# A change to a kernel

A Trainium2 kernel in raw Bass. Each change is traced through the code before it is run; then its result is given, and at the end why.

## The inputs

The reference program's inputs, by name, type and shape:

~~~text
r_dense: float32 [512, 128]
ids: int32 [512, 26]
tbl_0: float32 [12500, 128]
tbl_1: float32 [125000, 128]
tbl_2: float32 [1250, 128]
tbl_3: float32 [12500, 128]
tbl_4: float32 [1000, 128]
tbl_5: float32 [1000, 128]
tbl_6: float32 [1000, 128]
tbl_7: float32 [12500, 128]
tbl_8: float32 [12500, 128]
tbl_9: float32 [1250, 128]
tbl_10: float32 [12500, 128]
tbl_11: float32 [1250, 128]
tbl_12: float32 [1000, 128]
tbl_13: float32 [1250, 128]
tbl_14: float32 [1250, 128]
tbl_15: float32 [1250, 128]
tbl_16: float32 [1000, 128]
tbl_17: float32 [12500, 128]
tbl_18: float32 [1250, 128]
tbl_19: float32 [12500, 128]
tbl_20: float32 [12500, 128]
tbl_21: float32 [1250, 128]
tbl_22: float32 [1250, 128]
tbl_23: float32 [1000, 128]
tbl_24: float32 [1250, 128]
tbl_25: float32 [1250, 128]
W_top1: float32 [479, 512]
b_top1: float32 [512]
W_top2: float32 [512, 256]
b_top2: float32 [256]
W_top3: float32 [256, 1]
~~~

## The kernel

This version passes the check below.

~~~python
from contextlib import ExitStack
import concourse.bass as bass
from concourse import mybir
P = 128
BATCH = 512
TILES = BATCH // P
D = 128
SIZES = [12500, 125000, 1250, 12500, 1000, 1000, 1000, 12500, 12500, 1250, 12500, 1250, 1000, 1250, 1250, 1250, 1000,
         12500, 1250, 12500, 12500, 1250, 1250, 1000, 1250, 1250]
FIELDS = len(SIZES)
PLACES = FIELDS + 1
PAD = 32
SAMPLES = 4
Q = P // SAMPLES
H1 = 512
H2 = 256
ONEHOT = [4, 5, 6, 12, 16, 23]
OH_ROWS = 125
OH_CHUNKS = SIZES[ONEHOT[0]] // OH_ROWS
K_OH = len(ONEHOT)
ROW_TILES = 3
TABLES = 3
GATHERED = [f for f in range(FIELDS) if f not in ONEHOT]
PLACE_FIELDS = ONEHOT + GATHERED
CHUNKS = -(-FIELDS // 4)
EARLY = 4
FIRST = 1 + K_OH
BOUNDS = sorted({PLACES, 1 + 4 * EARLY, *range(FIRST, 1 + 4 * EARLY, 4), *range(1 + 4 * EARLY, PLACES, 4)})
GROUPS = [(a, b - a) for a, b in zip(BOUNDS, BOUNDS[1:])]
EARLY_GROUPS = sum(a < 1 + 4 * EARLY for a, _ in GROUPS)
HALVES = 4
QH = Q // HALVES
def stars(g, c0, c1):
    return c0, min(c1, (FIELDS - 1 - g) // 4 + 1)
def timeline():
    steps = [("dense", 0, 0)]
    for i in range(K_OH):
        steps.append(("onehot", 0, i))
    for t in range(TILES):
        last = t == TILES - 1
        before = []
        if t:
            before = [("gram", t - 1, (h, 0, CHUNKS)) for h in range(HALVES)]
            before += [("layer1", t - 1, (0, CHUNKS)), ("layer2", t - 1, 0)]
        for g in range(len(GROUPS)):
            steps.append(("rows", t, g))
            share = -(-len(before) // (EARLY_GROUPS - g)) if g < EARLY_GROUPS else 0
            steps += before[:share] if last else before[:-(-len(before) // (len(GROUPS) - g))]
            before = before[share:] if last else before[-(-len(before) // (len(GROUPS) - g)):]
            if last and g == EARLY_GROUPS - 1:
                before = []
                steps += [("gram", t, (h, 0, EARLY)) for h in range(HALVES)]
                steps.append(("layer1", t, (0, EARLY)))
    t = TILES - 1
    steps += [("gram", t, (h, EARLY, CHUNKS)) for h in range(HALVES)]
    steps += [("layer1", t, (EARLY, CHUNKS)), ("layer2", t, 0)]
    return steps
STEPS = timeline()
ACT_SAMPLES = 1
def dlrm_tower(nc, dense, ids, ids_oh, tbls, w1, w2, b2, w3, out):
    f32, f32r, i32 = mybir.dt.float32, mybir.dt.float32r, mybir.dt.int32
    ALU, ACT = mybir.AluOpType, mybir.ActivationFunctionType
    with ExitStack() as ctx:
        def sb(name, shape, dt=f32):
            return ctx.enter_context(nc.sbuf_tensor(name, shape, dt))
        def sem(name):
            return ctx.enter_context(nc.semaphore(name))
        idx = sb("idx", [P, TILES, FIELDS], i32)
        dense_sb = sb("dense_sb", [P, TILES, D])
        rows = sb("rows", [P, ROW_TILES, len(GATHERED), D])
        XT = sb("XT", [P, BATCH, PAD])
        XT_early = sb("XT_early", [P, P, PAD])
        Zt = sb("Zt", [P, CHUNKS, BATCH])
        w1_sb = sb("w1_sb", [P, CHUNKS + 1, H1])
        w2_sb = sb("w2_sb", [P, H1 // P, H2])
        b2_sb = sb("b2_sb", [P, H2])
        w3_sb = sb("w3_sb", [P, H2])
        ident = sb("ident", [P, P])
        h1 = sb("h1", [P, H1])
        h1T = sb("h1T", [P, H1 // P, P])
        h2 = sb("h2", [P, H2])
        h2w = sb("h2w", [P, H2])
        y = sb("y", [P, TILES])
        ids_bc = sb("ids_bc", [OH_ROWS, K_OH, BATCH], i32)
        rownum_i = sb("rownum_i", [OH_ROWS, OH_CHUNKS], i32)
        rownum = sb("rownum", [OH_ROWS, OH_CHUNKS])
        table = sb("table", [OH_ROWS, TABLES, OH_CHUNKS * D])
        t_hi = sb("t_hi", [OH_ROWS, 2, OH_CHUNKS * D], f32r)
        t_lo = sb("t_lo", [OH_ROWS, 2, OH_CHUNKS * D], f32r)
        hot = sb("hot", [OH_ROWS, 4, BATCH], f32r)
        tp = ctx.enter_context(nc.psum_tensor("tp", [P, 2, BATCH], f32))
        gr = ctx.enter_context(nc.psum_tensor("gr", [P, 2, QH, SAMPLES, PAD], f32))
        l1 = ctx.enter_context(nc.psum_tensor("l1", [P, H1], f32))
        l2 = ctx.enter_context(nc.psum_tensor("l2", [P, 2 * H2], f32))
        idx_in, dense_in, ids_in, w1_in, w2_in = (sem(n) for n in ("idx_in", "dense_in", "ids_in", "w1_in", "w2_in"))
        table_in = [sem(f"table_in{i}") for i in range(K_OH)]
        rows_in = [[sem(f"rows_in{t}_{g}") for g in range(len(GROUPS))] for t in range(TILES)]
        ident_zero, ident_ready, xt_ready, zt_ready = (sem(n) for n in ("ident_zero", "ident_ready", "xt_ready", "zt_ready"))
        iota_ready, rownum_ready = sem("iota_ready"), sem("rownum_ready")
        hi_ready, lo_ready, hot_ready, hot_used = (sem(n) for n in ("hi_ready", "lo_ready", "hot_ready", "hot_used"))
        early_zero, early_ready = sem("early_zero"), sem("early_ready")
        tp_full, tp_empty = sem("tp_full"), sem("tp_empty")
        gram_full, gram_dve, gram_act = sem("gram_full"), sem("gram_dve"), sem("gram_act")
        l1_full, h1_ready, l2_full, h2_sum, h2_ready, y_ready = (
            sem(n) for n in ("l1_full", "h1_ready", "l2_full", "h2_sum", "h2_ready", "y_ready"))
        y_out = sem("y_out")
        block = ctx.enter_context(nc.Block())
        @block.sync
        def _(sp):
            sp.dma_start(idx[:], ids.rearrange("(t p) f -> p t f", p=P)).then_inc(idx_in, 16)
            sp.dma_start(ids_bc[:], ids_oh.rearrange("(o k) b -> o k b", o=1).broadcast_to((OH_ROWS, K_OH, BATCH))
                         ).then_inc(ids_in, 16)
            for i, f in enumerate(ONEHOT):
                if i >= TABLES:
                    sp.wait_ge(lo_ready, i - TABLES + 1)
                sp.dma_start(table[:, i % TABLES, :], tbls[f].rearrange("(p c) d -> p (c d)", c=OH_CHUNKS)
                             ).then_inc(table_in[i], 16)
                if i == 0:
                    sp.dma_start(dense_sb[:], dense.rearrange("(t p) d -> p t d", p=P)).then_inc(dense_in, 16)
                if i == K_OH - 1:
                    sp.dma_start(w1_sb[:], w1).then_inc(w1_in, 16)
            sp.dma_start(w2_sb[:], w2.rearrange("(j p) k -> p j k", p=P)).then_inc(w2_in, 16)
            sp.dma_start(b2_sb[:], b2.rearrange("(o k) -> o k", o=1).broadcast_to((P, H2))).then_inc(w2_in, 16)
            sp.dma_start(w3_sb[:], w3.rearrange("k o -> o k").broadcast_to((P, H2))).then_inc(w2_in, 16)
            y_rows = out.rearrange("(t p) o -> p (t o)", p=P)
            for t in range(TILES):
                sp.wait_ge(y_ready, t + 1)
                with nc.allow_non_contiguous_dma(reason="one value per sample"):
                    sp.dma_start(y_rows[:, t:t + 1], y[:, t:t + 1]).then_inc(y_out, 16)
            sp.wait_ge(y_out, 16 * TILES)
        @block.gpsimd
        def _(pool):
            nc.gpsimd.memset(ident[:], 0.0).then_inc(ident_zero, 1)
            nc.gpsimd.iota(rownum_i[:], pattern=[[1, OH_CHUNKS]], base=0,
                           channel_multiplier=OH_CHUNKS).then_inc(iota_ready, 1)
            pool.wait_ge(ident_zero, 1)
            nc.gpsimd.affine_select(out=ident[:], in_=ident[:], compare_op=ALU.not_equal, fill=1.0, base=0,
                                    pattern=[[-1, P]], channel_multiplier=1).then_inc(ident_ready, 1)
            pool.wait_ge(idx_in, 16)
            for t in range(TILES):
                if t >= ROW_TILES:
                    pool.wait_ge(tp_full, 1 + len(GROUPS) * (t - ROW_TILES + 1))
                for g, (a, n) in enumerate(GROUPS):
                    for place in range(a, a + n):
                        f = PLACE_FIELDS[place - 1]
                        nc.gpsimd.indirect_dma_start(
                            rows[:, t % ROW_TILES, place - FIRST, :], None, tbls[f],
                            bass.IndirectOffsetOnAxis(ap=idx[:, t, f:f + 1], axis=0)).then_inc(rows_in[t][g], 16)
        @block.tensor
        def _(pe):
            banks, halves, hots = 0, 0, 0
            pe.wait_ge(ident_ready, 1)
            for kind, t, i in STEPS:
                if kind in ("dense", "rows", "onehot", "layer2"):
                    bank = banks % 2
                    if banks >= 2 and kind != "layer2":
                        pe.wait_ge(tp_empty, banks - 1)
                if kind == "dense":
                    pe.wait_ge(dense_in, 16)
                    for j in range(TILES):
                        last = nc.tensor.transpose(tp[:, bank, j * P:(j + 1) * P], dense_sb[:, j, :], ident[:])
                    last.then_inc(tp_full, 1)
                    banks += 1
                elif kind == "rows":
                    a, n = GROUPS[i]
                    pe.wait_ge(rows_in[t][i], 16 * n)
                    for j in range(n):
                        last = nc.tensor.transpose(tp[:, bank, j * P:(j + 1) * P], rows[:, t % ROW_TILES, a + j - FIRST, :],
                                                   ident[:])
                    last.then_inc(tp_full, 1)
                    banks += 1
                elif kind == "onehot":
                    pe.wait_ge(hi_ready, i + 1)
                    pe.wait_ge(lo_ready, i + 1)
                    for c in range(OH_CHUNKS):
                        hots += 1
                        pe.wait_ge(hot_ready, hots)
                        for part in (t_hi, t_lo):
                            last = nc.tensor.matmul(tp[:, bank, :], part[:, i % 2, c * D:(c + 1) * D],
                                                    hot[:, (hots - 1) % 4, :], start=c == 0 and part is t_hi,
                                                    stop=c == OH_CHUNKS - 1 and part is t_lo)
                        last.then_inc(hot_used, 1)
                    banks += 1
                elif kind == "gram":
                    h, c0, c1 = i
                    m0, m1 = 1 + 4 * c0, min(PLACES, 1 + 4 * c1)
                    pe.wait_ge(tp_empty, banks)
                    if c1 < CHUNKS:
                        pe.wait_ge(early_ready, EARLY_GROUPS + 1)
                    if halves == 0:
                        pe.wait_ge(xt_ready, 1)
                    if halves >= 2:
                        pe.wait_ge(gram_dve, halves - 1)
                        pe.wait_ge(gram_act, halves - 1)
                    xt = XT_early[:] if c1 < CHUNKS else XT[:, t * P:(t + 1) * P, :]
                    for q in range(QH):
                        b = SAMPLES * (h * QH + q)
                        last = nc.tensor.matmul(gr[:, halves % 2, q, :, m0 - 1:m1 - 1],
                                                xt[:, b:b + SAMPLES, :].rearrange("d s n -> d (s n)"),
                                                xt[:, b:b + SAMPLES, m0:m1], start=True, stop=True)
                    last.then_inc(gram_full, 1)
                    halves += 1
                elif kind == "layer1":
                    c0, c1 = i
                    if t == 0:
                        pe.wait_ge(w1_in, 16)
                    if c0 == 0:
                        if t:
                            pe.wait_ge(h1_ready, t)
                        nc.tensor.matmul(l1[:], XT[:, t * P:(t + 1) * P, 0],
                                         w1_sb[:, CHUNKS, :], start=True, stop=False)
                    pe.wait_ge(gram_dve, halves)
                    pe.wait_ge(gram_act, halves)
                    for c in range(c0, c1):
                        last = nc.tensor.matmul(l1[:], Zt[:, c, t * P:(t + 1) * P], w1_sb[:, c, :],
                                                start=False, stop=c == CHUNKS - 1)
                    if c1 == CHUNKS:
                        last.then_inc(l1_full, 1)
                elif kind == "layer2":
                    pe.wait_ge(h1_ready, t + 1)
                    pe.wait_ge(tp_empty, banks - 1)
                    for j in range(H1 // P):
                        last = nc.tensor.transpose(tp[:, bank, j * P:(j + 1) * P], h1[:, j * P:(j + 1) * P],
                                                   ident[:])
                    last.then_inc(tp_full, 1)
                    banks += 1
                    if t == 0:
                        pe.wait_ge(w2_in, 48)
                    if t:
                        pe.wait_ge(h2_sum, t)
                    pe.wait_ge(tp_empty, banks)
                    for j in range(H1 // P):
                        last = nc.tensor.matmul(l2[:, 0:H2], h1T[:, j, :], w2_sb[:, j, :], start=j == 0,
                                                stop=j == H1 // P - 1)
                    last.then_inc(l2_full, 1)
        def copy_gram(engine_copy, t, h, half, samples, c0, c1):
            for s in samples:
                for g in range(4):
                    a, b = stars(g, c0, c1)
                    blocks = gr[32 * s:32 * s + PLACES, half, :, s, :].rearrange("p q (c g) -> p q c g", g=4)
                    at = t * P + h * QH * SAMPLES + s
                    to = Zt[32 * g:32 * g + PLACES, a:b, at:at + (QH - 1) * SAMPLES + 1:SAMPLES]
                    last = engine_copy(to.rearrange("p c q -> p q c"),
                                       blocks[:, :, a:b, g])
            return last
        @block.scalar
        def _(act):
            banks, transposed, halves = 0, 0, 0
            act.wait_ge(zt_ready, 1)
            for kind, t, i in STEPS:
                if kind == "onehot":
                    act.wait_ge(table_in[i], 16)
                    if i >= 2:
                        act.wait_ge(hot_used, OH_CHUNKS * (i - 1))
                    nc.scalar.copy(t_hi[:, i % 2, :], table[:, i % TABLES, :]).then_inc(hi_ready, 1)
                    act.wait_ge(hot_used, OH_CHUNKS * (i + 1))
                    nc.scalar.copy(XT[:, :, 1 + i],
                                   tp[:, banks % 2, :]).then_inc(tp_empty, 1)
                    banks += 1
                elif kind == "gram":
                    h, c0, c1 = i
                    act.wait_ge(gram_full, halves + 1)
                    copy_gram(nc.scalar.copy, t, h, halves % 2, range(SAMPLES - ACT_SAMPLES, SAMPLES), c0,
                              c1).then_inc(gram_act, 1)
                    halves += 1
                elif kind in ("dense", "rows", "layer2"):
                    transposed += 1
                    act.wait_ge(tp_full, transposed)
                    if kind == "dense":
                        act.wait_ge(xt_ready, 1)
                        nc.scalar.copy(XT[:, :, 0],
                                       tp[:, banks % 2, :]).then_inc(tp_empty, 1)
                    elif kind == "rows":
                        a, n = GROUPS[i]
                        if t == TILES - 1 and i < EARLY_GROUPS:
                            nc.scalar.copy(
                                XT_early[:, :, a:a + n],
                                tp[:, banks % 2, 0:n * P].rearrange("p (n b) -> p b n", n=n)).then_inc(early_ready, 1)
                        nc.scalar.copy(
                            XT[:, t * P:(t + 1) * P, a:a + n],
                            tp[:, banks % 2, 0:n * P].rearrange("p (n b) -> p b n", n=n)).then_inc(tp_empty, 1)
                    else:
                        nc.scalar.copy(h1T[:].rearrange("p j b -> p (j b)"), tp[:, banks % 2, :]).then_inc(tp_empty, 1)
                    banks += 1
        @block.vector
        def _(dve):
            banks, halves, hots = 0, 0, 0
            nc.vector.memset(XT_early[:], 0.0).then_inc(early_zero, 1)
            dve.wait_ge(early_zero, 1)
            nc.vector.memset(XT[:, :, PLACES:PAD], 0.0).then_inc(xt_ready, 1)
            dve.wait_ge(iota_ready, 1)
            nc.vector.tensor_copy(rownum[:], rownum_i[:]).then_inc(rownum_ready, 1)
            dve.wait_ge(rownum_ready, 1)
            nc.vector.memset(Zt[:], 1.0).then_inc(zt_ready, 1)
            dve.wait_ge(zt_ready, 1)
            dve.wait_ge(ids_in, 16)
            for kind, t, i in STEPS:
                if kind == "rows" and t == TILES - 1 and i == 0:
                    dve.wait_ge(tp_empty, banks)
                    nc.vector.tensor_copy(XT_early[:, :, 0:FIRST],
                                          XT[:, t * P:(t + 1) * P, 0:FIRST]).then_inc(early_ready, 1)
                if kind in ("dense", "onehot"):
                    banks += 1
                if kind == "onehot":
                    for c in range(OH_CHUNKS):
                        if hots >= 4:
                            dve.wait_ge(hot_used, hots - 3)
                        if c == 1:
                            dve.wait_ge(hi_ready, i + 1)
                            nc.vector.tensor_tensor(t_lo[:, i % 2, :], table[:, i % TABLES, :], t_hi[:, i % 2, :].bitcast(f32),
                                                    ALU.subtract).then_inc(lo_ready, 1)
                        nc.vector.tensor_scalar(hot[:, hots % 4, :], ids_bc[:, i, :], rownum[:, c:c + 1], None,
                                                ALU.is_equal).then_inc(hot_ready, 1)
                        hots += 1
                elif kind == "gram":
                    h, c0, c1 = i
                    dve.wait_ge(gram_full, halves + 1)
                    copy_gram(nc.vector.tensor_copy, t, h, halves % 2, range(SAMPLES - ACT_SAMPLES), c0,
                              c1).then_inc(gram_dve, 1)
                    halves += 1
                elif kind == "layer1" and i[1] == CHUNKS:
                    dve.wait_ge(l1_full, t + 1)
                    if t:
                        dve.wait_ge(l2_full, t)
                    nc.vector.tensor_scalar(h1[:], l1[:], 0.0, None, ALU.max).then_inc(h1_ready, 1)
                elif kind == "layer2":
                    dve.wait_ge(l2_full, t + 1)
                    if t == 0:
                        dve.wait_ge(w2_in, 48)
                    else:
                        dve.wait_ge(y_ready, t)
                    nc.vector.tensor_tensor(h2[:], l2[:, 0:H2], b2_sb[:], ALU.add).then_inc(h2_sum, 1)
                    dve.wait_ge(h2_sum, t + 1)
                    nc.vector.scalar_tensor_tensor(out=h2w[:], in0=h2[:], scalar=0.0, in1=w3_sb[:], op0=ALU.max,
                                                   op1=ALU.mult, accum_out=y[:, t:t + 1]).then_inc(y_ready, 1)
def kernel(**inputs):
    import numpy as np
    import concourse.bacc as bacc
    from concourse import mybir as mb
    from concourse.bass_utils import run_bass_kernel_spmd as run
    nc = bacc.Bacc("TRN2", target_bir_lowering=False, num_devices=1)
    place_of = {0: 0, **{f + 1: 1 + i for i, f in enumerate(PLACE_FIELDS)}}
    top1 = np.asarray(inputs["W_top1"])
    w1 = np.zeros((P, CHUNKS + 1, H1), top1.dtype)
    row = 0
    for n in range(PLACES):
        for m in range(n + 1, PLACES):
            a, b = sorted((place_of[n], place_of[m]))
            w1[32 * ((b - 1) % 4) + a, (b - 1) // 4] = top1[row]
            row += 1
    w1[PLACES, 0] = np.asarray(inputs["b_top1"])
    w1[:, CHUNKS] = top1[row:]
    ids = np.asarray(inputs["ids"])
    arrays = {"dense": inputs["r_dense"], "ids": ids, "ids_oh": ids[:, ONEHOT].T, "w1": w1, "w2": inputs["W_top2"],
              "b2": inputs["b_top2"], "w3": inputs["W_top3"]}
    arrays.update({f"tbl_{f}": inputs[f"tbl_{f}"] for f in range(FIELDS)})
    arrays = {n: np.ascontiguousarray(a) for n, a in arrays.items()}
    aps = {n: nc.dram_tensor(n, a.shape, mb.dt.from_np(a.dtype), kind="ExternalInput").ap() for n, a in arrays.items()}
    out = nc.dram_tensor("y_out_dram", (BATCH, 1), mb.dt.float32, kind="ExternalOutput").ap()
    dlrm_tower(nc, aps["dense"], aps["ids"], aps["ids_oh"], [aps[f"tbl_{f}"] for f in range(FIELDS)], aps["w1"],
               aps["w2"], aps["b2"], aps["w3"], out)
    r = run(nc, [arrays], core_ids=[0])
    return r.results[0]["y_out_dram"]
~~~

## The check

Each version is built for the chip and then run in the instruction-level simulator with its race detector on. The run must end, and the outputs must be finite and agree with the reference within bounds. A version can fail by a data race, a semaphore race, a deadlock, NaN or inf, wrong values, a read of memory that it has not written, or a refusal by the build. The simulator fills memory that was never written with NaN and refuses most reads of bytes that still belong to an earlier tile.

## Change 1, to the kernel above

~~~diff
--- before.py
+++ after.py
@@ -18,7 +18,7 @@
 OH_ROWS = 125
 OH_CHUNKS = SIZES[ONEHOT[0]] // OH_ROWS
 K_OH = len(ONEHOT)
-ROW_TILES = 3
+ROW_TILES = 2
 TABLES = 3
 GATHERED = [f for f in range(FIELDS) if f not in ONEHOT]
 PLACE_FIELDS = ONEHOT + GATHERED
@@ -36,27 +36,29 @@
     steps = [("dense", 0, 0)]
     for i in range(K_OH):
         steps.append(("onehot", 0, i))
-    for t in range(TILES):
-        last = t == TILES - 1
-        before = []
-        if t:
-            before = [("gram", t - 1, (h, 0, CHUNKS)) for h in range(HALVES)]
-            before += [("layer1", t - 1, (0, CHUNKS)), ("layer2", t - 1, 0)]
-        for g in range(len(GROUPS)):
-            steps.append(("rows", t, g))
-            share = -(-len(before) // (EARLY_GROUPS - g)) if g < EARLY_GROUPS else 0
-            steps += before[:share] if last else before[:-(-len(before) // (len(GROUPS) - g))]
-            before = before[share:] if last else before[-(-len(before) // (len(GROUPS) - g)):]
-            if last and g == EARLY_GROUPS - 1:
-                before = []
-                steps += [("gram", t, (h, 0, EARLY)) for h in range(HALVES)]
-                steps.append(("layer1", t, (0, EARLY)))
+        if i >= K_OH // 2:
+            steps.append(("rows", 0, i - K_OH // 2))
+    steps += [("rows", 0, g) for g in range(K_OH - K_OH // 2, len(GROUPS))]
+    for t in range(1, TILES):
+        c0 = EARLY if t - 1 in SPLIT else 0
+        early = t in SPLIT
+        grams = [("gram", t - 1, (h, c0, CHUNKS)) for h in range(HALVES)]
+        steps += [("rows", t, 0), *grams[:2], ("rows", t, 1), *grams[2:], ("rows", t, 2)]
+        steps.append(("layer1", t - 1, (c0, CHUNKS)))
+        steps += [("gram", t, (h, 0, EARLY)) for h in range(HALVES)] if early else []
+        steps += [("rows", t, 3), ("turn", t - 1, 0)]
+        steps += [("layer1", t, (0, EARLY))] if early else []
+        steps += [("rows", t, g) for g in range(4, len(GROUPS) - 1)]
+        steps += [("layer2", t - 1, 0), ("rows", t, len(GROUPS) - 1)]
     t = TILES - 1
     steps += [("gram", t, (h, EARLY, CHUNKS)) for h in range(HALVES)]
-    steps += [("layer1", t, (EARLY, CHUNKS)), ("layer2", t, 0)]
+    steps += [("layer1", t, (EARLY, CHUNKS)), ("turn", t, 0), ("layer2", t, 0)]
     return steps
+SPLIT = [2, 3]
 STEPS = timeline()
-ACT_SAMPLES = 1
+ACT_SAMPLES = 2
+def transposes(step):
+    return sum(kind in ("dense", "rows", "turn") for kind, _, _ in STEPS[:STEPS.index(step) + 1])
 def dlrm_tower(nc, dense, ids, ids_oh, tbls, w1, w2, b2, w3, out):
     f32, f32r, i32 = mybir.dt.float32, mybir.dt.float32r, mybir.dt.int32
     ALU, ACT = mybir.AluOpType, mybir.ActivationFunctionType
@@ -69,7 +71,7 @@
         dense_sb = sb("dense_sb", [P, TILES, D])
         rows = sb("rows", [P, ROW_TILES, len(GATHERED), D])
         XT = sb("XT", [P, BATCH, PAD])
-        XT_early = sb("XT_early", [P, P, PAD])
+        XT_early = sb("XT_early", [P, len(SPLIT), P, PAD])
         Zt = sb("Zt", [P, CHUNKS, BATCH])
         w1_sb = sb("w1_sb", [P, CHUNKS + 1, H1])
         w2_sb = sb("w2_sb", [P, H1 // P, H2])
@@ -81,7 +83,7 @@
         h2 = sb("h2", [P, H2])
         h2w = sb("h2w", [P, H2])
         y = sb("y", [P, TILES])
-        ids_bc = sb("ids_bc", [OH_ROWS, K_OH, BATCH], i32)
+        ids_bc = sb("ids_bc", [OH_ROWS, TABLES, BATCH], i32)
         rownum_i = sb("rownum_i", [OH_ROWS, OH_CHUNKS], i32)
         rownum = sb("rownum", [OH_ROWS, OH_CHUNKS])
         table = sb("table", [OH_ROWS, TABLES, OH_CHUNKS * D])
@@ -92,7 +94,8 @@
         gr = ctx.enter_context(nc.psum_tensor("gr", [P, 2, QH, SAMPLES, PAD], f32))
         l1 = ctx.enter_context(nc.psum_tensor("l1", [P, H1], f32))
         l2 = ctx.enter_context(nc.psum_tensor("l2", [P, 2 * H2], f32))
-        idx_in, dense_in, ids_in, w1_in, w2_in = (sem(n) for n in ("idx_in", "dense_in", "ids_in", "w1_in", "w2_in"))
+        idx_in, dense_in, w1_in, w2_in = (sem(n) for n in ("idx_in", "dense_in", "w1_in", "w2_in"))
+        ids_in = [sem(f"ids_in{i}") for i in range(K_OH)]
         table_in = [sem(f"table_in{i}") for i in range(K_OH)]
         rows_in = [[sem(f"rows_in{t}_{g}") for g in range(len(GROUPS))] for t in range(TILES)]
         ident_zero, ident_ready, xt_ready, zt_ready = (sem(n) for n in ("ident_zero", "ident_ready", "xt_ready", "zt_ready"))
@@ -108,13 +111,15 @@
         @block.sync
         def _(sp):
             sp.dma_start(idx[:], ids.rearrange("(t p) f -> p t f", p=P)).then_inc(idx_in, 16)
-            sp.dma_start(ids_bc[:], ids_oh.rearrange("(o k) b -> o k b", o=1).broadcast_to((OH_ROWS, K_OH, BATCH))
-                         ).then_inc(ids_in, 16)
             for i, f in enumerate(ONEHOT):
                 if i >= TABLES:
                     sp.wait_ge(lo_ready, i - TABLES + 1)
                 sp.dma_start(table[:, i % TABLES, :], tbls[f].rearrange("(p c) d -> p (c d)", c=OH_CHUNKS)
                              ).then_inc(table_in[i], 16)
+                if i >= TABLES:
+                    sp.wait_ge(hot_used, OH_CHUNKS * (i - TABLES + 1))
+                sp.dma_start(ids_bc[:, i % TABLES, :], ids_oh[i:i + 1, :].broadcast_to((OH_ROWS, BATCH))
+                             ).then_inc(ids_in[i], 16)
                 if i == 0:
                     sp.dma_start(dense_sb[:], dense.rearrange("(t p) d -> p t d", p=P)).then_inc(dense_in, 16)
                 if i == K_OH - 1:
@@ -139,7 +144,7 @@
             pool.wait_ge(idx_in, 16)
             for t in range(TILES):
                 if t >= ROW_TILES:
-                    pool.wait_ge(tp_full, 1 + len(GROUPS) * (t - ROW_TILES + 1))
+                    pool.wait_ge(tp_full, transposes(("rows", t - ROW_TILES, len(GROUPS) - 1)))
                 for g, (a, n) in enumerate(GROUPS):
                     for place in range(a, a + n):
                         f = PLACE_FIELDS[place - 1]
@@ -151,9 +156,9 @@
             banks, halves, hots = 0, 0, 0
             pe.wait_ge(ident_ready, 1)
             for kind, t, i in STEPS:
-                if kind in ("dense", "rows", "onehot", "layer2"):
+                if kind in ("dense", "rows", "onehot", "turn"):
                     bank = banks % 2
-                    if banks >= 2 and kind != "layer2":
+                    if banks >= 2:
                         pe.wait_ge(tp_empty, banks - 1)
                 if kind == "dense":
                     pe.wait_ge(dense_in, 16)
@@ -186,13 +191,14 @@
                     m0, m1 = 1 + 4 * c0, min(PLACES, 1 + 4 * c1)
                     pe.wait_ge(tp_empty, banks)
                     if c1 < CHUNKS:
-                        pe.wait_ge(early_ready, EARLY_GROUPS + 1)
+                        pe.wait_ge(early_zero, 1)
+                        pe.wait_ge(early_ready, (EARLY_GROUPS + 1) * (SPLIT.index(t) + 1))
                     if halves == 0:
                         pe.wait_ge(xt_ready, 1)
                     if halves >= 2:
                         pe.wait_ge(gram_dve, halves - 1)
                         pe.wait_ge(gram_act, halves - 1)
-                    xt = XT_early[:] if c1 < CHUNKS else XT[:, t * P:(t + 1) * P, :]
+                    xt = XT_early[:, SPLIT.index(t), :, :] if c1 < CHUNKS else XT[:, t * P:(t + 1) * P, :]
                     for q in range(QH):
                         b = SAMPLES * (h * QH + q)
                         last = nc.tensor.matmul(gr[:, halves % 2, q, :, m0 - 1:m1 - 1],
@@ -216,14 +222,14 @@
                                                 start=False, stop=c == CHUNKS - 1)
                     if c1 == CHUNKS:
                         last.then_inc(l1_full, 1)
-                elif kind == "layer2":
+                elif kind == "turn":
                     pe.wait_ge(h1_ready, t + 1)
-                    pe.wait_ge(tp_empty, banks - 1)
                     for j in range(H1 // P):
                         last = nc.tensor.transpose(tp[:, bank, j * P:(j + 1) * P], h1[:, j * P:(j + 1) * P],
                                                    ident[:])
                     last.then_inc(tp_full, 1)
                     banks += 1
+                elif kind == "layer2":
                     if t == 0:
                         pe.wait_ge(w2_in, 48)
                     if t:
@@ -246,35 +252,38 @@
         @block.scalar
         def _(act):
             banks, transposed, halves = 0, 0, 0
-            act.wait_ge(zt_ready, 1)
+            act.wait_ge(table_in[0], 16)
+            nc.scalar.copy(t_hi[:, 0, :], table[:, 0, :]).then_inc(hi_ready, 1)
             for kind, t, i in STEPS:
                 if kind == "onehot":
-                    act.wait_ge(table_in[i], 16)
-                    if i >= 2:
-                        act.wait_ge(hot_used, OH_CHUNKS * (i - 1))
-                    nc.scalar.copy(t_hi[:, i % 2, :], table[:, i % TABLES, :]).then_inc(hi_ready, 1)
+                    if i + 1 < K_OH:
+                        act.wait_ge(table_in[i + 1], 16)
+                        if i:
+                            act.wait_ge(hot_used, OH_CHUNKS * i)
+                        nc.scalar.copy(t_hi[:, (i + 1) % 2, :], table[:, (i + 1) % TABLES, :]).then_inc(hi_ready, 1)
                     act.wait_ge(hot_used, OH_CHUNKS * (i + 1))
                     nc.scalar.copy(XT[:, :, 1 + i],
                                    tp[:, banks % 2, :]).then_inc(tp_empty, 1)
                     banks += 1
                 elif kind == "gram":
                     h, c0, c1 = i
+                    if halves == 0:
+                        act.wait_ge(zt_ready, 1)
                     act.wait_ge(gram_full, halves + 1)
                     copy_gram(nc.scalar.copy, t, h, halves % 2, range(SAMPLES - ACT_SAMPLES, SAMPLES), c0,
                               c1).then_inc(gram_act, 1)
                     halves += 1
-                elif kind in ("dense", "rows", "layer2"):
+                elif kind in ("dense", "rows", "turn"):
                     transposed += 1
                     act.wait_ge(tp_full, transposed)
                     if kind == "dense":
-                        act.wait_ge(xt_ready, 1)
                         nc.scalar.copy(XT[:, :, 0],
                                        tp[:, banks % 2, :]).then_inc(tp_empty, 1)
                     elif kind == "rows":
                         a, n = GROUPS[i]
-                        if t == TILES - 1 and i < EARLY_GROUPS:
+                        if t in SPLIT and i < EARLY_GROUPS:
                             nc.scalar.copy(
-                                XT_early[:, :, a:a + n],
+                                XT_early[:, SPLIT.index(t), :, a:a + n],
                                 tp[:, banks % 2, 0:n * P].rearrange("p (n b) -> p b n", n=n)).then_inc(early_ready, 1)
                         nc.scalar.copy(
                             XT[:, t * P:(t + 1) * P, a:a + n],
@@ -285,23 +294,19 @@
         @block.vector
         def _(dve):
             banks, halves, hots = 0, 0, 0
-            nc.vector.memset(XT_early[:], 0.0).then_inc(early_zero, 1)
-            dve.wait_ge(early_zero, 1)
-            nc.vector.memset(XT[:, :, PLACES:PAD], 0.0).then_inc(xt_ready, 1)
             dve.wait_ge(iota_ready, 1)
             nc.vector.tensor_copy(rownum[:], rownum_i[:]).then_inc(rownum_ready, 1)
             dve.wait_ge(rownum_ready, 1)
-            nc.vector.memset(Zt[:], 1.0).then_inc(zt_ready, 1)
-            dve.wait_ge(zt_ready, 1)
-            dve.wait_ge(ids_in, 16)
             for kind, t, i in STEPS:
-                if kind == "rows" and t == TILES - 1 and i == 0:
-                    dve.wait_ge(tp_empty, banks)
-                    nc.vector.tensor_copy(XT_early[:, :, 0:FIRST],
+                if kind == "rows" and t in SPLIT and i == 0:
+                    dve.wait_ge(tp_empty, looked_up)
+                    nc.vector.tensor_copy(XT_early[:, SPLIT.index(t), :, 0:FIRST],
                                           XT[:, t * P:(t + 1) * P, 0:FIRST]).then_inc(early_ready, 1)
-                if kind in ("dense", "onehot"):
+                if kind in ("dense", "rows", "onehot", "turn"):
                     banks += 1
                 if kind == "onehot":
+                    looked_up = banks
+                    dve.wait_ge(ids_in[i], 16)
                     for c in range(OH_CHUNKS):
                         if hots >= 4:
                             dve.wait_ge(hot_used, hots - 3)
@@ -309,11 +314,17 @@
                             dve.wait_ge(hi_ready, i + 1)
                             nc.vector.tensor_tensor(t_lo[:, i % 2, :], table[:, i % TABLES, :], t_hi[:, i % 2, :].bitcast(f32),
                                                     ALU.subtract).then_inc(lo_ready, 1)
-                        nc.vector.tensor_scalar(hot[:, hots % 4, :], ids_bc[:, i, :], rownum[:, c:c + 1], None,
+                        nc.vector.tensor_scalar(hot[:, hots % 4, :], ids_bc[:, i % TABLES, :], rownum[:, c:c + 1], None,
                                                 ALU.is_equal).then_inc(hot_ready, 1)
                         hots += 1
+                    if i == K_OH - 1:
+                        nc.vector.memset(XT[:, :, PLACES:PAD], 0.0).then_inc(xt_ready, 1)
+                        nc.vector.memset(Zt[:], 1.0).then_inc(zt_ready, 1)
+                        nc.vector.memset(XT_early[:, :, :, 1 + 4 * EARLY:PAD], 0.0).then_inc(early_zero, 1)
                 elif kind == "gram":
                     h, c0, c1 = i
+                    if halves == 0:
+                        dve.wait_ge(zt_ready, 1)
                     dve.wait_ge(gram_full, halves + 1)
                     copy_gram(nc.vector.tensor_copy, t, h, halves % 2, range(SAMPLES - ACT_SAMPLES), c0,
                               c1).then_inc(gram_dve, 1)
~~~

### Trace

1. The diff, hunk by hunk.
- `ROW_TILES` goes 3 to 2 (`rows` slots). `timeline` is rewritten: row steps sit among the one-hot steps, a "turn" step is split from "layer2", and tiles in `SPLIT = [2, 3]` get early grams. `ACT_SAMPLES` becomes 2, and `transposes` is new.
- `XT_early` gains a dimension of 2. `ids_bc` shrinks to `TABLES` slots, with an `ids_in` list.
- SP: one ids DMA per table, behind `hot_used`. Pool: waits on the `transposes(...)` count.
- PE: bank wait for "turn", `early_zero`, and a scaled `early_ready`.
- ACT: `t_hi` is made one table ahead, and `zt_ready` moves to the first gram. DVE: memsets move to after one-hot 5, and the early copy waits on `looked_up`.

2. Constants. `BOUNDS` = 7, 11, 15, 17, 21, 25, 27. `GROUPS` = (7,4), (11,4), (15,2), (17,4), (21,4), (25,2), so there are six groups. `EARLY_GROUPS` = 3, `CHUNKS` = 7, `OH_CHUNKS` = 8, `QH` = 8. The prologue is dense, oh0, oh1, oh2, oh3, rows0, oh4, rows1, oh5, rows2, then rows 3, 4, 5. `range(3, 6)` loses and repeats no group.

3. Space. Bytes per partition: idx 416, dense_sb 2048, rows 20480, XT 65536, XT_early 32768, Zt 14336, w1 16384, w2 4096, b2 and w3 2048, ident 512, h1 and h1T 4096, h2 and h2w 2048, y 16, ids_bc 6144, rownums 64, table 12288, t_hi and t_lo 16384, hot 8192. The sum is 207856. The Trainium skill's SBUF page gives about 208 KiB usable, 212992 bytes. The three changes are -10240, +16384 and -6144, which is exactly zero. PSUM is tp 2, gr 4, l1 1, l2 1: eight banks as before.

4. Does ACT overwrite `t_hi` too soon? In step i it writes slot (i+1)%2, last read by one-hot i-1. At i=1 it waits for `hot_used` 8, so one-hot 0 is done. At i=4 it waits for 32, so one-hots 0 to 3 are done. DVE's read of that slot for `t_lo` precedes those matmuls through `pe.wait_ge(lo_ready, i + 1)`. At i=0 slot 1 is fresh. Step 5 makes nothing, for six `hi_ready` increments in all.

5. `table` and `ids_bc` rings. Table 3 reuses slot 0 after `lo_ready` 1, and that subtraction itself waited for `hi_ready`, so both readers are done. Ids 3 reuse slot 0 after `hot_used` 8. Those matmuls waited on `hot_ready` for all eight hots of one-hot 0, so the DVE reads are over. Ids 5 wait for 24. DVE reads slot `i % TABLES` after `ids_in[i]`, each semaphore having one DMA. The source `ids_oh[i:i+1, :]` is (1, 512), broadcast to (125, 512).

6. Can the look-ahead form a cycle? ACT step i needs `table_in[i + 1]`. For i=3, table 4 needs `lo_ready` 2, and SP must first pass ids 3's wait for `hot_used` 8; both belong to one-hots 0 and 1. Ids 4 wait for 16, and DVE needs them only in one-hot 4. PE's one-hot 4 needs hi(4), made by ACT in step 3 after `hot_used` 24, before rows0. PE reaches one-hot 4 after rows0, which waits only for gathers and `tp_empty` 4. DVE never waits for row steps here. Every wait points backward.

7. The `tp` ring. PE at count `banks` waits for `tp_empty` of `banks - 1`, so the use two back is evacuated. ACT walks the same `STEPS` and increments once for each dense, onehot, rows and turn. `tp_full` rises for dense, rows and turn only, which is ACT's `transposed`. "layer2" no longer uses a bank; its `tp_empty >= banks` covers the turn copy into `h1T` and rows 4 behind it. The next `h1T` write follows a `tp_full` that PE posts after the earlier layer2 matmuls, and matmuls complete in program order.

8. Two `rows` slots. For t=2 Pool waits for the transpose count through ("rows", 0, 5): dense plus six rows, 7. For t=3 the count runs through ("rows", 1, 5): adding six rows and one turn gives 14. Both equal what `tp_full` holds at that point, so PE has finished the slot. PE needs no tile 2 gather to reach 7, and none of tile 3 to reach 14.

9. Who writes every `XT_early` byte? DVE zeroes columns 17 to 31 of both slots, DVE copies 0 to 6, ACT copies 7 to 16 by groups 0 to 2. Together that is all 32. PE waits for `early_zero` 1 and `early_ready` 4 or 8. Is the shared `early_ready` ambiguous at 4? Tile 3's DVE and ACT increments come after each engine's tile 2 early gram copies. Those wait for `gram_full`, posted after PE passed 4. So the first wait needs exactly DVE's one and ACT's three; the second needs all eight.

10. `looked_up`. DVE counts dense 1, oh0 to oh3 5, rows0 6, oh4 7, rows1 8, oh5 9. ACT's ninth `tp_empty` is oh5's copy into XT column 6. DVE's read of columns 0 to 6 is therefore ordered; ACT's concurrent rows writes start at column 7.

11. Late memsets. XT's pad is columns 27 to 31, and ACT writes only up to 26. PE's first gram waits for `xt_ready`. Zt becomes 1.0 before any gram copy: both ACT and DVE wait for `zt_ready` at `halves == 0`. Bias row 27 of chunk 0 is written by nothing else, and layer1 follows `gram_dve`, which follows that wait.

12. Gram copies with `ACT_SAMPLES` 2. DVE reads partitions 0-26 and 32-58, ACT reads 64-90 and 96-122. The banks are shared, but the quadrants differ, which the Trainium skill's PSUM page reports as clean. The Zt destinations differ by sample modulo 4. The buffer is reused only after both `gram_dve` and `gram_act` reach `halves - 1`.

13. `l1` across the split. At t=2 the order is layer1(1,(0,7)), early grams, rows3, turn 1, layer1(2,(0,4)), which waits for `h1_ready` 2, so DVE has read `l1`. At t=3, layer1(2,(4,7)) continues with `start=False`, and nothing touched `l1` between. Tile 3 repeats this with `h1_ready` 3. Each tile gets chunks 0 to 6 once and its dense term once. Late grams write gr columns 16 to 25, exactly the chunks 4 to 6 copied.

14. `h1` reuse. DVE's write for tile t waits for `l2_full` t; turn t-1 precedes those matmuls on PE. For tile 1 that is layer2(0), issued during t=1, before layer1(1) at t=2. `l2` is protected by `h2_sum`. The tail is gram, layer1, turn, layer2 of tile 3, and four y DMAs complete `y_out` 64.

15. Weighing. No fault was met. The riskiest new access is PE's read of `XT_early` per split tile, with zeroing and filling from two engines; `pe.wait_ge(early_ready, (EARLY_GROUPS + 1) * (SPLIT.index(t) + 1))` with `early_zero` closes it. The forecast is a pass, with small residual doubt over the shared semaphore and the tight but unchanged space.

Verdict before the run: it passes the check (chance of passing: 91 in 100).

### Result

The version passed the check.

## Why change 1 passed

A near version was refused by the build:

~~~text
AssertionError: ran out of SBUF while allocating tensor hot (dt.float32r[125, 4, 512]); need 8192B, have 7008B (base=222336, top=229344)
  line 383, in kernel: dlrm_tower(nc, aps["dense"], aps["ids"], aps["ids_oh"], [aps[f"tbl_{f}"] for f in range(FIELDS)], aps["w1"],
  line 92, in dlrm_tower: hot = sb("hot", [OH_ROWS, 4, BATCH], f32r)
  line 67, in sb: return ctx.enter_context(nc.sbuf_tensor(name, shape, dt))
~~~

From that version to this one (the hunks that bear on the fault; 7 others are left out):

~~~diff
--- before.py
+++ after.py
@@ -84,5 +84,5 @@
         h2w = sb("h2w", [P, H2])
         y = sb("y", [P, TILES])
-        ids_bc = sb("ids_bc", [OH_ROWS, K_OH, BATCH], i32)
+        ids_bc = sb("ids_bc", [OH_ROWS, TABLES, BATCH], i32)
         rownum_i = sb("rownum_i", [OH_ROWS, OH_CHUNKS], i32)
         rownum = sb("rownum", [OH_ROWS, OH_CHUNKS])
@@ -113,10 +113,12 @@
             sp.dma_start(idx[:], ids.rearrange("(t p) f -> p t f", p=P)).then_inc(idx_in, 16)
             for i, f in enumerate(ONEHOT):
-                sp.dma_start(ids_bc[:, i, :], ids_oh[i:i + 1, :].broadcast_to((OH_ROWS, BATCH))
-                             ).then_inc(ids_in[i], 16)
                 if i >= TABLES:
                     sp.wait_ge(lo_ready, i - TABLES + 1)
                 sp.dma_start(table[:, i % TABLES, :], tbls[f].rearrange("(p c) d -> p (c d)", c=OH_CHUNKS)
                              ).then_inc(table_in[i], 16)
+                if i >= TABLES:
+                    sp.wait_ge(hot_used, OH_CHUNKS * (i - TABLES + 1))
+                sp.dma_start(ids_bc[:, i % TABLES, :], ids_oh[i:i + 1, :].broadcast_to((OH_ROWS, BATCH))
+                             ).then_inc(ids_in[i], 16)
                 if i == 0:
                     sp.dma_start(dense_sb[:], dense.rearrange("(t p) d -> p t d", p=P)).then_inc(dense_in, 16)
@@ -322,5 +315,5 @@
                             nc.vector.tensor_tensor(t_lo[:, i % 2, :], table[:, i % TABLES, :], t_hi[:, i % 2, :].bitcast(f32),
                                                     ALU.subtract).then_inc(lo_ready, 1)
-                        nc.vector.tensor_scalar(hot[:, hots % 4, :], ids_bc[:, i, :], rownum[:, c:c + 1], None,
+                        nc.vector.tensor_scalar(hot[:, hots % 4, :], ids_bc[:, i % TABLES, :], rownum[:, c:c + 1], None,
                                                 ALU.is_equal).then_inc(hot_ready, 1)
                         hots += 1
~~~

The easiest place to break was SBUF space, and after it the reuse of `ids_bc` slots. `XT_early` grows by 16384 bytes per partition; `rows` gives back 10240. The near version kept `K_OH` = 6 ids slots, 12288 bytes, and allocation stopped at `hot`: 8192 needed, 7008 left, 1184 short. With `ids_bc = sb("ids_bc", [OH_ROWS, TABLES, BATCH], i32)` the buffer takes 6144 bytes. The 6144 saved make the change's net growth zero and leave 4960 bytes after `hot`. The deciding rule, that all tensors must fit below `top`, comes from the message; the sizes come from the code.

Three slots serve six id rows, so reuse needs ordering. `sp.wait_ge(hot_used, OH_CHUNKS * (i - TABLES + 1))` holds ids 3, 4 and 5 until 8, 16 and 24 chunks have been used. Each such matmul had waited on `hot_ready`, so DVE had finished reading the slot. DVE reads `ids_bc[:, i % TABLES, :]` only after its own `ids_in[i]`. The near version's run shows only the space refusal; the ring without its wait was not run.

On a chip. No chip run of this version is shown, and a pass in the simulator leaves that open.

The trace in hindsight. The forecast was right. Step 3 decided the space question and step 5 the ring that pays for it. Recount: the listed tensors come to 207856 bytes, and -10240, +16384 and -6144 sum to zero. The ring waits of 8 and 24, the transpose counts 7 and 14, and `looked_up` = 9 also hold. The pass settles, for the build and simulator, the doubts left in step 15 over the shared `early_ready` and the tight space. No step rested on left-out lines.

To carry over. When one SBUF buffer grows and another becomes a ring to pay for it, add up every tensor in bytes, then check that each refill of a slot waits on a semaphore raised only after the slot's last reader.
